# A change to a kernel

A Trainium2 kernel in raw Bass. Each change is traced through the code before it is run; then its result is given, and at the end why.

## The inputs

From the reference program:

~~~python
kernel_name = 'mk_seq_preln_d2_jaxref_r8_e4fa82'
~~~

The reference program's inputs, by name, type and shape:

~~~text
L0_attn_x: float32 [2, 1024, 256]
L0_attn_norm_w: float32 [256]
L0_attn_norm_b: float32 [256]
L0_attn_x_proj_w: float32 [256, 256]
L0_attn_dt_proj_w: float32 [256, 128]
L0_attn_dt_proj_b: float32 [256]
L0_attn_A_log: float32 [256, 64]
L0_attn_D_param: float32 [256]
L0_attn_out_proj_w: float32 [256, 256]
L0_ffn_Wg: float32 [256, 8]
L0_ffn_w1: float32 [8, 256, 1024]
L0_ffn_w2: float32 [8, 1024, 256]
L1_attn_Wq: float32 [256, 256]
L1_attn_bq: float32 [256]
L1_attn_Wk: float32 [256, 256]
L1_attn_bk: float32 [256]
L1_attn_Wv: float32 [256, 256]
L1_attn_bv: float32 [256]
L1_attn_Wo: float32 [256, 256]
L1_attn_bo: float32 [256]
L1_ffn_w_gate: float32 [1024, 256]
L1_ffn_w_up: float32 [1024, 256]
L1_ffn_w_down: float32 [256, 1024]
~~~

## The kernel

This version passes the check below. Parts that the changes do not touch are left out, as marked.

~~~python
from contextlib import ExitStack
from math import gcd
import numpy as np
import concourse.bass as bass
from concourse import mybir
P = 128
F32 = mybir.dt.float32
BF16 = mybir.dt.bfloat16
U32 = mybir.dt.uint32
ALU = mybir.AluOpType
ACT = mybir.ActivationFunctionType
AX = mybir.AxisListType
BATCH, SEQ, D = 2, 1024, 256
TOK = BATCH * SEQ
TILES = TOK // P
DH = D // P
RANK, STATE, CSPAN = 128, 64, 64
EXPERTS, FF = 8, 1024
CAP = -(-5 * TOK * 2 // (4 * EXPERTS))
SLOTS = EXPERTS * CAP
# ... lines 21 to 28 stand in the diff
        self.q, self.met = q, {}
    def wait_ge(self, sem, value):
        if value > self.met.get(id(sem), 0):
            self.q.wait_ge(sem, value)
            self.met[id(sem)] = value
class Tally:
    def __init__(self, sem):
        self.sem, self.n = sem, 0
    def up(self, by=1):
        self.n += by
        return by
class Kit:
    def __init__(self, nc, ctx):
        self.nc, self.ctx, self.named = nc, ctx, {}
        self.pe, self.act, self.dve = Queue(nc.tensor), Queue(nc.scalar), Queue(nc.vector)
        self.pool, self.sp = Queue(nc.gpsimd), Queue(nc.sync)
        psum = ctx.enter_context(nc.psum_tensor("psum", [P, 8 * 512], F32))
        self.psum = psum
        self.banks = [psum[:, 512 * i:512 * (i + 1)] for i in range(8)]
        self.products = [0] * 8
        self.dve_own = Tally(self.sem("dve_own"))
        self.act_own = Tally(self.sem("act_own"))
    def sem(self, name):
        if name not in self.named:
            self.named[name] = self.ctx.enter_context(self.nc.semaphore("s_" + name))
        return self.named[name]
    def sb(self, name, shape, dt=F32, ctx=None):
        return (ctx or self.ctx).enter_context(self.nc.sbuf_tensor(name, shape, dt))
    def dram(self, name, shape, dt=F32):
        return self.nc.dram_tensor(name, shape, dt).ap()
class BankTable:
    def __init__(self, k, banks, keys):
        self.of, count = {}, k.products
# ... lines 62 to 65 left out
        self.full = [k.sem(f"full{b}") for b in range(banks)]
        self.evac = [k.sem(f"evac{b}") for b in range(banks)]
        self.banks = k.banks
# ... lines 69 to 83 left out
T = 64
CHUNKS = TOK // T
CPB = SEQ // T
G = 16
GROUPS = P // G
ROWG = 4
RCH = P // ROWG
LAG = 2
S = 8
# ... lines 93 to 97 left out
def build(nc, a, out):
    with ExitStack() as ctx:
        k = Kit(nc, ctx)
        sem = k.sem
        s = dict(parts_d=k.dram("parts_d", [NP, DH, P, TOK], BF16),
# ... lines 103 to 106 left out
                 ident=k.sb("ident", [P, P]), eps=k.sb("eps", [P, 1]),
                 slots=k.sb("slots", [P, 2, TILES], U32), shared=k.sb("shared", [P, P * P // 2]),
# ... lines 109 to 113 left out
        k.pool.q.memset(s["one"][:, :], 1.0).then_inc(sem("ones"), 1)
        with ExitStack() as scan_ctx:
            sb = lambda name, shape, dt=F32: k.sb(name, shape, dt, scan_ctx)
            s |= dict(cmat=sb("cmat", [P, BATCH, CSPAN]), cstat=sb("cstat", [P, CSPAN, 32]),
                      rows=sb("rows", [P, 2, RCH, T], BF16), zero=sb("zero", [P, DX]),
                      xdiag=sb("xdiag", [P, 2, BLKS, S // 2, P, 2], BF16), bstat=sb("bstat", [P, 2, BLKS, P], BF16),
# ... lines 120 to 126 stand in the diff
           ("sum", 1), ("turn", 2), ("split", 1), ("project", 2), ("scale", 3), ("softplus", 2),
           ("sum", 2), ("turn", 3), ("split", 2), ("project", 3), ("softplus", 3), ("sum", 3), ("split", 3))
def prepare_products():
    for step, blk in PREPARE:
        if step == "turn":
# ... lines 132 to 139 left out
def load_rows(k, s, c):
# ... lines 141 to 144 left out
    for at in range(S):
        k.sp.q.dma_start(s["xdiag"][NP * DH * at:NP * DH * (at + 1), buf, :, at // 2].rearrange("r b d e -> r b (d e)"),
                         x_src[at]).then_inc(ld, 16)
    for dh in range(DH):
# ... lines 149 to 157 left out
def prepare(k, a, s):
    pe, act, dve, pool, sp, sem = k.pe, k.act, k.dve, k.pool, k.sp, k.sem
    ident = s["ident"]
    with ExitStack() as ctx:
        sb = lambda name, shape, dt=F32: k.sb(name, shape, dt, ctx)
# ... lines 163 to 168 left out
        for n in range(2):
            dt_parts.append(sb(f"dt_parts{n}", [P, 3, DH, 512], BF16))
            x_parts.append(sb(f"x_parts{n}", [P, 3, 8 * D + 2], BF16))
            if n == 0:
# ... lines 173 to 178 left out
                mom = sb("mom", [P, TILES, 2])
# ... lines 180 to 185 left out
        stats = sb("stats", [P, TILES, 6])
        sd = sb("sd", [P, 2, TILES])
        rstd = sb("rstd", [P, 2, TILES])
# ... lines 189 to 272 left out
        def on_act():
# ... lines 274 to 285 left out
            act.wait_ge(sem("ones"), 1)
# ... lines 287 to 290 left out
                act.q.activation(sd[:, 0, t], mom[:, t, 1], ACT.Sqrt, bias=s["eps"][:, 0:1]).then_inc(sem("p_sd"), 1)
                act.wait_ge(sem("p_var"), n + 1)
                act.q.activation(sd[:, 1, t], var[:, t], ACT.Sqrt, bias=s["eps"][:, 0:1]).then_inc(sem("p_sd"), 1)
            def turn(blk):
# ... lines 295 to 359 left out
        def on_dve():
            own = k.dve_own
            def settle():
                dve.wait_ge(own.sem, own.n)
# ... lines 364 to 404 left out
            def turn(blk):
# ... lines 406 to 476 left out
        def on_pe():
            pe.wait_ge(sem("consts"), 32)
            pe.wait_ge(sem("w_first"), 48)
            def turn(blk):
# ... lines 481 to 540 left out
TOTAL = CHUNKS * GROUPS
NB = 3
NR = 4
HS = 5
ZEROS = 4
CT = P // T
# ... lines 547 to 569 stand in the diff
    def stamp(name, *args):
        nonlocal z, open_z
        if name in Z_WRITE:
            open_z = True
            return (name, *args, z)
# ... lines 575 to 580 stand in the diff
            blk, steps = routing[0]
            if ending and any(name in Z_WRITE for name, *args in steps[0]):
                return
            for name, *args in steps.pop(0):
                yield stamp(name, blk, *args)
            if not steps:
                routing.pop(0)
    def finish(i, what):
        nonlocal ending
        if what == "yT":
# ... lines 591 to 605 stand in the diff
            if hand_on:
                while open_z:
                    yield from advance()
                yield stamp("first", c)
            yield ("stream", gi)
# ... lines 611 to 614 left out
        for _ in range(1 if c < CHUNKS - 2 else 3):
# ... lines 616 to 620 left out
        for at, what in TILE_END:
# ... lines 622 to 628 left out
        if gi == 2 * GROUPS + 2:
            yield ("load_epilogue", 1)
        if j == GROUPS // 2 and 4 <= c < 4 + 2 * ZEROS:
            yield ("zero_slots", c - 4)
        if gi == TOTAL - 1:
# ... lines 634 to 639 stand in the diff
    with ExitStack() as ctx:
# ... lines 641 to 649 stand in the diff
        u0 = sb("u0", [P, 2, P + 32])
        w_out = sb("w_out", [P, DH, D])
        skip = sb("skip_c", [P, 2, DH, P])
# ... lines 653 to 670 stand in the diff
        bank_y, bank_z = k.banks[6], k.banks[7]
        schedule = list(scan_schedule())
        x1_at = {c: z + 1 for kind, *x in schedule if kind == "resid" for c, z in (x,)}
        u0_at = {c: z + 1 for kind, *x in schedule if kind == "first_out" for c, z in (x,)}
        n_carried = lambda gi: gi + 1 - GROUPS * (gi // (GROUPS * CPB) + 1)
        half_slot = lambda c, half: (2 * c + half) % HS
        first_d = lambda j, half: 64 * (j // 4) + 32 * half + 8 * (j % 4)
        weights = ((w_out, "w_out", "w_out"),
                   (wg, "w_gate8", "route_w"),
                   (tri_f, "c_tri", "route_w"),
                   (erow, "c_erow", "route_w"),
# ... lines 682 to 687 stand in the diff
                if i >= 2:
                    sp.wait_ge(sem("projected"), i - 1)
                    sp.wait_ge(sem("z_free"), x1_at[i - 2])
# ... lines 691 to 694 left out
            for kind, *x in schedule:
                if kind == "load_parts":
                    c = x[0]
                    sp.wait_ge(sem("inputs"), GROUPS * (c - 1))
# ... lines 699 to 704 left out
                elif kind == "resid":
                    c = x[0]
                    sp.wait_ge(sem("z_free"), x1_at[c])
                    sp.q.dma_start(s["x1_d"][c * P:(c + 1) * P, :], x1o[:, c % NR, :]).then_inc(sem(f"x1_st{c % NR}"), 16)
                elif kind == "load_epilogue":
                    load_epilogue(x[0])
                elif kind == "load_weights":
                    for tile, name, done in weights:
                        sp.q.dma_start(tile[:, :, :], a[name]).then_inc(sem(done), 16)
# ... lines 714 to 725 left out
                elif kind == "load_experts":
                    sp.wait_ge(sem("inputs"), TOTAL)
                    for e in range(2):
                        for w, name in zip(expert_weights(s["shared"]), ("w1", "w2")):
# ... lines 730 to 735 stand in the diff
                pe.wait_ge(sem(f"rows_ld{c % 2}"), ROWS_LD * (c // 2 + 1))
                if gi:
                    pe.wait_ge(sem("exp"), 2 * gi)
# ... lines 739 to 745 left out
            def stream(gi):
# ... lines 747 to 753 left out
                if gi >= 2:
                    pe.wait_ge(sem("scan"), gi - 1)
# ... lines 756 to 762 left out
            def y(c, js):
                if js[0] == 0:
                    pe.wait_ge(sem("scan"), GROUPS * (c + 1))
                    if c >= CT:
                        pe.wait_ge(sem("y_out"), c // CT)
                    pe.wait_ge(sem("c_placed"), c // CPB + 1)
                first, last = sorted((half_slot(c, 0), half_slot(c, 1)))
# ... lines 770 to 778 left out
            def project_out(c, dh, z):
                if dh == 0:
                    pe.wait_ge(sem(f"skip_ld{c % 2}"), 16 * (c // 2 + 1))
                    pe.wait_ge(sem("w_out"), 16)
                    pe.wait_ge(sem("z_free"), z)
                pe.q.matmul(bank_z[:, 0:256], y_t[:, dh, :], w_out[:, dh, :], start=dh == 0, stop=False)
                ins = pe.q.matmul(bank_z[:, 0:256], skip[:, c % 2, dh, :], w_out[:, dh, :], start=False, stop=dh == 1)
# ... lines 786 to 792 stand in the diff
                elif kind == "y":
                    y(*x)
                elif kind == "first":
# ... lines 796 to 798 left out
                    pe.wait_ge(sem("z_free"), z)
                    pe.q.matmul(bank_z[:, 384:512], bstat[0:n, c % 2, 0, :], xdiag[0:n, c % 2, 0, 0, :, 0], start=True, stop=True
                                ).then_inc(sem("first"), 1)
                elif kind == "yT":
                    c, z = x
                    pe.wait_ge(sem("y_out"), c + 1)
                    pe.wait_ge(sem("z_free"), z)
                    for th in range(2):
                        ins = pe.q.transpose(bank_z[:, th * P:(th + 1) * P], y_sb[:, th, :], ident[:, :])
                    ins.then_inc(sem("yT"), 1)
# ... lines 809 to 812 left out
                elif kind == "tr":
                    blk, i, z = x
                    at = ROUTED[blk][0] % NR
                    pe.wait_ge(normed.sem, blk + 1)
                    pe.wait_ge(sem("route_w"), 64)
                    pe.wait_ge(sem("z_free"), z)
# ... lines 819 to 842 stand in the diff
                for half in range(2):
                    e = 2 * gi + half
                    act.wait_ge(sem("prod"), gi + 1)
                    if gi >= NB:
                        act.wait_ge(sem("scan"), gi - NB + 1)
                    act.q.activation(decay[:, gi % NB, 8 * half:8 * half + 8, :], per_d(bank_a[half]), ACT.Exp
                                     ).then_inc(sem("exp"), 1)
                if gi:
                    hand_on(gi - 1)
            def hand_on(gi):
                if gi // GROUPS % CPB:
                    act.wait_ge(sem("inputs"), gi + 1)
                    act.wait_ge(sem("carry_made"), 2 * n_carried(gi))
                    act.q.copy(per_d(bank_in[gi % 2])[:, :, 0], carry[:, gi % NB, :]).then_inc(sem("handed_on"), 1)
# ... lines 857 to 866 left out
            sds, exps, tiles, firsts = Tally(sem("r_mom")), Tally(sem("r_sub")), Tally(sem("r_xT")), Tally(sem("first"))
            for kind, *x in schedule:
# ... lines 869 to 873 left out
                elif kind == "first_out":
# ... lines 875 to 877 left out
                    if c >= 2:
                        act.wait_ge(sem("carry_made"), 2 * n_carried(GROUPS * (c - 1) - 1))
                    act.q.copy(u0[:, c % 2, 0:P], bank_z[:, 384:512]).then_inc(sem("z_free"), 1)
                elif kind == "y":
                    c, js = x
                    if js[0] == 0 and c % CPB == 0:
                        place_c(c // CPB)
                elif kind == "y_out":
                    i = x[0]
                    act.wait_ge(sem("y"), CT * (i + 1))
                    if i:
                        act.wait_ge(sem("yT"), i)
                    for th in range(CT):
                        for half in range(2):
                            at = half_slot(CT * i + th, half) > half_slot(CT * i + th, 1 - half)
# ... lines 893 to 895 left out
                    ins.then_inc(sem("y_out"), 1)
                elif kind == "yt":
                    c, z = x
                    act.wait_ge(sem("yT"), c + 1)
                    if c:
                        act.wait_ge(sem("projected"), c)
                    yts = bank_z[:, 0:256].rearrange("p (th t j) -> p th t j", th=2, j=2)
                    act.q.copy(y_t[:, 0, :].rearrange("p (th t) -> p th t", th=2), yts[:, :, :, 0])
                    act.q.copy(y_t[:, 1, :].rearrange("p (th t) -> p th t", th=2), yts[:, :, :, 1]
                               ).then_inc(sem("z_free"), 1)
                elif kind == "sd":
                    n = ROUTED[x[0]][1]
# ... lines 908 to 922 stand in the diff
                dve.wait_ge(own.sem, own.n)
            def stream(gi):
                if gi >= LAG:
                    scan(gi - LAG)
            def scan(gi):
# ... lines 928 to 932 left out
                if gi in (GROUPS, 2 * GROUPS):
                    dve.wait_ge(sem(f"parts_st{gi // GROUPS - 1}"), 2 * PARTS_ST)
                    dve.wait_ge(sem(f"x_st{gi // GROUPS - 1}"), 2 * X_ST - (X_LAST if gi > GROUPS else 0))
# ... lines 936 to 943 left out
                dve.q.tensor_tensor_scan(
                    out=h[:, half_slot(c, half), ch:ch + G, :].rearrange("p d t -> p (d t)"),
                    data0=decay[:, gi % NB, :, :].rearrange("p d t -> p (d t)"), data1=bank_in[gi % 2],
                    initial=0.0, op0=ALU.mult, op1=ALU.add).then_inc(sem("scan"), 1)
            def done(ins):
# ... lines 949 to 955 stand in the diff
                    continue
                if kind == "scan":
                    scan(*x)
                    continue
                if kind == "resid":
# ... lines 961 to 963 left out
                    if c >= NR:
                        dve.wait_ge(sem(f"x1_st{c % NR}"), 16 * (c // NR))
                    dve.wait_ge(sem("r_normed"), n_normed)
                    dve.q.tensor_tensor(x1o[:, c % NR, :], bank_z[:, 0:256], xres[:, c % 2, :], ALU.add
                                        ).then_inc(sem("z_free"), 1)
# ... lines 969 to 985 stand in the diff
                        ins = dve.q.bn_stats(stats[:, i, :], x1o[:, at + i, :])
                    done(ins)
                elif kind == "aggr":
                    settle()
                    for i in range(n):
# ... lines 991 to 998 stand in the diff
                    dve.wait_ge(sem("r_mom"), blk + 1)
                    if blk and at == 0:
                        dve.wait_ge(sem("scattered"), 32 * first)
                    for i in range(n):
                        ins = dve.q.tensor_scalar(xl[:, at + i, 0:D], x1o[:, at + i, :], mom[:, i, 0:1], rstd[:, i:i + 1],
                                                  ALU.subtract, ALU.mult)
                    ins.then_inc(sem("r_normed"), 1)
                    dve.wait_ge(sem("route_w"), 64)
# ... lines 1007 to 1100 stand in the diff
                    gi = x[0]
                    if gi == GROUPS * CPB // 4:
                        pool.wait_ge(sem("route_w"), 64)
                        pool.q.tensor_copy(tri[:, :, :], tri_f[:, :, :]).then_inc(sem("tri"), 1)
                    c, j = divmod(gi, GROUPS)
                    first = decay[:, gi % NB, :, 0]
                    pool.wait_ge(sem("exp"), 2 * gi + 2)
                    if c % CPB:
                        n, whole = n_carried(gi), carry[:, gi % NB, :]
                        half, ch = divmod(G * j, P // 2)
                        pool.wait_ge(sem("scan"), gi - GROUPS + 1)
# ... lines 1112 to 1115 left out
                        pool.wait_ge(sem("z_free"), u0_at[c])
# ... lines 1117 to 1119 left out
                        pool.q.tensor_tensor(whole.rearrange("p (h i) -> p h i", h=2), whole.rearrange("p (h i) -> p h i", h=2), own,
                                             ALU.add).then_inc(sem("carry_made"), 1)
                        pool.wait_ge(sem("carry_made"), 2 * n)
                    pool.q.memset(first, 0.0).then_inc(sem("carried"), 1)
                elif kind == "scatter":
# ... lines 1125 to 1131 stand in the diff
                    ).then_inc(sem("scattered"), 16)
            pool.wait_ge(sem("scattered"), 32 * TILES)
        on_sp()
# ... lines 1135 to 1142 left out
def experts(k, a, s, ctx, later):
    pe, act, dve, pool, sp, sem = k.pe, k.act, k.dve, k.pool, k.sp, k.sem
    sb = lambda name, shape, dt=F32: k.sb(name, shape, dt, ctx)
# ... lines 1146 to 1148 left out
    gate = sb("gate", [P, EXPERTS, ST])
# ... lines 1150 to 1154 left out
    ident = s["ident"]
# ... lines 1156 to 1168 left out
    def on_pe():
        def transposes(e):
            pe.wait_ge(sem(f"xd_ld{e % 2}"), 16 * (e // 2 + 1))
            for key in t_keys(e):
                _, _, dh, first, n = key
# ... lines 1174 to 1178 left out
        def up(e):
            weights_here(pe, e, "w1")
            for key in t_keys(e):
                pe.wait_ge(*table.is_evac(key))
            for key in u_keys(e):
                _, _, f, c = key
                pe.wait_ge(*table.is_free(key))
                for dh in range(DH):
                    ins = pe.q.matmul(table.bank(key)[:, 0:half_cap], w1[:, e % 2, dh, f * P:(f + 1) * P],
                                      xdt[:, e % 2, dh, c * half_cap:(c + 1) * half_cap], start=dh == 0, stop=dh == 1)
                ins.then_inc(*table.fulls(key))
# ... lines 1190 to 1206 left out
    def place(key):
        e = key[1]
        if key[0] == "t":
            _, _, dh, first, n = key
            return xdt[:, e % 2, dh, first * P:(first + n) * P], n * P
        if key[0] == "u":
            _, _, f, c = key
# ... lines 1214 to 1216 left out
        kind, e = key[0], key[1]
# ... lines 1218 to 1239 left out
    def on_dve():
        own = k.dve_own
        def done(ins):
            ins.then_inc(own.sem, own.up())
            dve.wait_ge(own.sem, own.n)
        def slot_info(e):
# ... lines 1246 to 1252 left out
            dve.q.tensor_tensor(gate[:, e, :], gate[:, e, :], col(GATE), ALU.add).then_inc(sem("slot_info"), 1)
# ... lines 1254 to 1302 left out
def rest(k, a, out, s):
    with ExitStack() as keep:
        sb = lambda name, shape, dt=F32: k.sb(name, shape, dt, keep)
# ... lines 1306 to 1311 left out
        def later():
            k.sp.q.dma_start(x1[:, :, :], s["x1_d"].rearrange("(i p) d -> p i d", p=P)).then_inc(k.sem("x1_ld"), 16)
            for name, tile in wts.items():
# ... lines 1315 to 1321 stand in the diff
BLOCKS = TILES // NT
PER_SEQ = TILES // BATCH
SECOND = [("ready", 0), ("tr", ("a", 0)), ("ready", 1),
          ("qkv", 0), ("tr", ("a", 1)), ("ready", 2), ("qkv", 1), ("bias", 0), ("bias", 1), ("heads", 0),
          ("tr", ("a", 2)), ("attend", 0), ("qkv", 2), ("ready", 3), ("attend", 1), ("ao", 0), ("tr", ("a", 3)),
# ... lines 1327 to 1348 left out
def second_layer(k, s, ctx, x1, wts, out):
    pe, act, dve, pool, sp, sem = k.pe, k.act, k.dve, k.pool, k.sp, k.sem
    sb = lambda name, shape, dt=F32: k.sb(name, shape, dt, ctx)
    ident, eps = s["ident"], s["eps"]
# ... lines 1353 to 1355 left out
    xl = sb("xl", [P, 2, NT, D])
    xt = sb("xt", [P, 2, DH, 512])
# ... lines 1358 to 1363 left out
    at = sb("at", [P, 2, 2, 512])
# ... lines 1365 to 1367 left out
    stats, mom = sb("l2_stats", [P, 2, TILES, 6]), sb("l2_mom", [P, 2, TILES, 2])
    sd, rstd = sb("l2_sd", [P, 2, TILES]), sb("l2_rstd", [P, 2, TILES])
    warm = sb("warm", [P, 1])
# ... lines 1371 to 1377 left out
    def placed(q):
        for i in range(2):
            q.wait_ge(sem(f"eo_st{i}"), 16 * ST * (EXPERTS // 2))
# ... lines 1381 to 1389 left out
    def on_dve():
# ... lines 1391 to 1394 left out
        def combine(blk):
            flat = lambda v: v.rearrange("p n d -> p (n d)")
            tiles = slice(NT * blk, NT * (blk + 1))
# ... lines 1398 to 1403 left out
        def norm(key):
            w, blk, no = int(key[0] == "m"), key[1], norm_no[key]
            tiles = tiles_of(blk)
# ... lines 1407 to 1511 left out
    def on_act():
# ... lines 1513 to 1515 left out
        def norm(key):
# ... lines 1517 to 1529 left out
        for step, x in SECOND:
# ... lines 1531 to 1536 left out
            elif step == "qkv":
                for hh in range(2):
                    key = ("q", x, hh)
                    act.wait_ge(*table.is_full(key))
                    act.q.activation(qt[:, hh, 512 * x:512 * (x + 1)], table.bank(key)[:, :], ACT.Relu,
                                     bias=s["bq"][:, hh:hh + 1]).then_inc(*table.evacs(key))
# ... lines 1543 to 1644 left out
    def on_sp():
        placed(sp)
        for blk in range(BLOCKS):
            if blk >= 2:
                sp.wait_ge(sem("x2"), NT * (blk - 1))
            for j in range(2):
                at = TOK * j + 512 * blk
                sp.q.dma_start(got[:, blk % 2, j, :, :], s["picked_d"][at:at + 512, :].rearrange("(n p) d -> p n d", p=P)
                               ).then_inc(sem(f"got{blk % 2}"), 16)
        for blk in range(BLOCKS):
# ... lines 1655 to 1667 left out
def lay_out(v):
# ... lines 1669 to 1673 left out
    proj = np.concatenate([dt_w, b_w, b_w, c_w, c_w])
# ... lines 1675 to 1718 left out
~~~

## The check

Each version is built for the chip and then run in the instruction-level simulator with its race detector on. The run must end, and the outputs must be finite and agree with the reference within bounds. A version can fail by a data race, a semaphore race, a deadlock, NaN or inf, wrong values, a read of memory that it has not written, or a refusal by the build. The simulator fills memory that was never written with NaN and refuses most reads of bytes that still belong to an earlier tile. The race detector takes semaphore waits and drains, with what follows from them, as order. Queue order serves between TensorE's matmuls and transposes, except in the row-tile case below; on another engine it does not order a compute instruction's write after an earlier compute instruction's read, whatever the distance. It also counts as data races, when nothing orders them, two engines on one PSUM bank and 32-partition quadrant, reads included; two matmuls from different row tiles of one tiling mode into one bank and quadrant; and two Pool instructions in which different Q7 cores both read or both write the same 16 partitions, the cores being counted from each operand's start partition. A wait on an engine's compute instruction covers its earlier compute instructions. Most reads of SBUF or PSUM bytes last written under another tensor's name are refused, padding included.

## Change 1, to the kernel above

~~~diff
--- before.py
+++ after.py
@@ -21,8 +21,8 @@
 ST = CAP // P
 FT = FF // P
 HEADS, DK = 16, 16
-TOKEN, TOP, GATE = D, D + 1, D + 2
-DX = D + 4
+TOKEN, TOP, GATE = D, D + 1, D + 3
+DX = D + 5
 EPS = 1e-5
 class Queue:
     def __init__(self, q):
@@ -120,7 +120,6 @@
                       astat=s["shared"][:, :].bitcast(BF16).rearrange("p (c m) -> p c m", m=P))
             prepare(k, a, s)
             selective_scan(k, a, s)
-            nc.all_engine_barrier()
         rest(k, a, out, s)
 PREPARE = (("moments", (0,)), ("scale", 0), ("turn", 0), ("moments", (1, 2, 3)), ("project", 0), ("scale", 1), ("softplus", 0),
            ("sum", 0), ("turn", 1), ("split", 0), ("project", 1), ("scale", 2), ("softplus", 1),
@@ -547,23 +546,21 @@
 Y_STEPS = ((0, 1, 2, 3), (), (4, 5, 6, 7), (), (8, 9, 10, 11), (), (12, 13, 14, 15))
 TILE_END = ((0, "y_out"), (2, "yT"), (3, "yt"), (4, "proj"), (4, "proj2"), (6, "resid"))
 ROUTED = ((0, 4), (4, 4), (8, 4), (12, 3), (15, 1))
+NORM = ("stats", "aggr", "sd", "rstd", "norm")
+CHOOSE = ("logit", "top", "index", "sub", "exp", "float", "hot", "ind")
+WEIGH = ("sum", "inv", "gate")
+SETTLE = ("pick", "where", "kept", "slot")
 def router_steps(blk):
     n = ROUTED[blk][1]
-    yield from ([("stats",)], [("aggr",)], [("sd",)], [], [("rstd",)], [("norm",)])
+    yield from ([(name,)] for name in NORM)
     for i in range(n):
-        yield ([("logit", i - 1)] if i else []) + [("tr", i)]
+        yield ([("mm", i - 1)] if i else []) + [("tr", i)]
         yield [("xt", i)]
-        yield [("mm", i)]
-    yield [("logit", n - 1)]
-    for name in ("max", "sub", "exp", "sum", "inv", "prob", "top", "index", "float", "hot", "ind", "rank", "place",
-                 "cum", "carry", "add", "kept", "base"):
-        yield [(name,)]
-    for j in range(2):
-        for name in ("pick", "where", "keep", "keeps", "gate", "slot"):
-            yield [(name, j)]
+    yield [("mm_last", n - 1)]
+    yield from ([(name,)] for name in (*CHOOSE, "rank", *WEIGH, *SETTLE, "count"))
     for i in range(n):
         yield [("scatter", i, j) for j in range(2)]
-Z_WRITE = {"tr": "xt", "mm": "logit", "rank": "place", "yT": "yt", "proj": "resid", "first": "first_out"}
+Z_WRITE = {"tr": "xt", "mm_last": "logit", "rank": "pick", "yT": "yt", "proj": "resid", "first": "first_out"}
 Z_DONE = {v: x for x, v in Z_WRITE.items()}
 def scan_schedule():
     routing, z, open_z, ending = [], 0, False, False
@@ -575,6 +572,8 @@
         if name in Z_DONE:
             open_z, z = False, z + 1
             return (name, *args, z - 1)
+        if name in ("mm", "proj2"):
+            return (name, *args, z)
         return (name, *args)
     def advance():
         if routing:
@@ -591,15 +590,15 @@
             while open_z:
                 yield from advance()
             ending = True
-        yield ("proj2", i, z) if what == "proj2" else stamp(what, i)
+        yield stamp(what, i)
         if what == "resid":
             ending = False
             if i + 2 < TILES:
                 yield ("load_epilogue", i + 2)
-            for b, (first, n) in enumerate(ROUTED):
+            for b, (first, n) in enumerate(ROUTED[:-2]):
                 if i == first + n - 1:
                     routing.append((b, list(router_steps(b))))
-    for gi in range(TOTAL + GROUPS + LAG + len(TILE_END)):
+    for gi in range(TOTAL + LAG):
         c, j = divmod(gi, GROUPS)
         if gi < TOTAL:
             hand_on = j == 0 and c % CPB
@@ -634,6 +633,30 @@
             yield ("load_experts",)
     while routing:
         yield from advance()
+    b3, b4 = len(ROUTED) - 2, len(ROUTED) - 1
+    early = [[("turn", b3), ("turned", b3)], [], []]
+    yield from ((name, b3) for name in NORM)
+    for js in (js for js in Y_STEPS if js):
+        yield ("y", CHUNKS - 1, js)
+        if js[-1] > 4:
+            yield from early.pop(0)
+    scores = [("score", b3, i) for i in range(ROUTED[b3][1])]
+    for _, what in TILE_END:
+        yield stamp(what, TILES - 1)
+        if what in ("y_out", "yT", "proj2"):
+            yield scores.pop(0)
+    yield from ((name, b4) for name in NORM)
+    yield from (("turn", b4), ("turned", b4), ("score", b4, 0))
+    yield from ((name, b3) for name in CHOOSE)
+    yield ("rank", b3)
+    yield from ((name, b4) for name in CHOOSE[:-1])
+    yield from ((name, b3) for name in WEIGH)
+    yield from ((name, b3) for name in (*SETTLE, "count"))
+    yield from (("scatter", b3, i, j) for i in range(ROUTED[b3][1]) for j in range(2))
+    yield (CHOOSE[-1], b4)
+    yield ("rank", b4)
+    yield from ((name, b4) for name in (*WEIGH, *SETTLE))
+    yield from (("scatter", b4, i, j) for i in range(ROUTED[b4][1]) for j in range(2))
 def selective_scan(k, a, s):
     pe, act, dve, pool, sp, sem = k.pe, k.act, k.dve, k.pool, k.sp, k.sem
     ident, eps, slots = s["ident"], s["eps"], s["slots"]
@@ -641,9 +664,9 @@
         sb = lambda name, shape, dt=F32: k.sb(name, shape, dt, ctx)
         h = sb("h", [P, HS, P // 2, T])
         x1o, xl = sb("x1o", [P, NR, D]), sb("r_xl", [P, NR, DX])
-        logit_, prob_, oh0_, oh1_, place_, kept_, tmp_, cum_, cs_, top_ = (
-            sb("r_" + n, [P, NR, EXPERTS]) for n in ("logit", "prob", "oh0", "oh1", "place", "kept", "tmp", "cum", "cs", "top"))
-        xt = sb("r_xt", [P, DH, P])
+        logit_, top_, less_, prob_ = (sb("r_" + n, [P, NR, EXPERTS]) for n in ("logit", "top", "less", "prob"))
+        hot_, own_ = sb("r_hot", [P, NR, 2, EXPERTS]), sb("r_own", [P, NR, 2, EXPERTS])
+        xt = sb("r_xt", [P, NR, DH, P])
         tri_f, tri = sb("r_tri_f", [P, 2, P]), sb("r_tri", [P, 2, P], BF16)
         decay = sb("decay", [P, NB, G, T])
         carry = sb("carry", [P, NB, G])
@@ -653,18 +676,17 @@
         xres = sb("xres", [P, 2, D])
         y_sb = sb("y_sb", [P, 2, P])
         y_t = sb("y_t", [P, DH, P])
-        e3 = [P, NR, EXPERTS]
         wg = sb("r_wg", [P, DH, EXPERTS])
         erow = sb("r_erow", [P, 2, EXPERTS])
         token = sb("r_token", [P, 1, TILES])
         stats, mom = sb("r_stats", [P, NR, 6]), sb("r_mom", [P, NR, 2])
         sd, rstd = sb("r_sd", [P, NR]), sb("r_rstd", [P, NR])
-        ind_ = sb("r_ind", e3, BF16)
-        top_i = sb("r_top_i", e3, U32)
-        top_f = sb("r_top_f", [P, NR, 2])
-        red_ = sb("r_red", [P, 3, NR])
-        ones = sb("r_ones", [P, NR])
-        before = sb("r_before", [P, EXPERTS])
+        warm = sb("r_warm", [P, 1])
+        ind_ = sb("r_ind", [P, NR, EXPERTS], BF16)
+        top_i = sb("r_top_i", [P, NR, EXPERTS], U32)
+        total, inv = sb("r_total", [P, NR]), sb("r_inv", [P, NR])
+        share_, where_, kept_, over_, at_ = (sb("r_" + n, [P, NR, 2]) for n in ("share", "where", "kept", "over", "at"))
+        here, before = sb("r_here", [P, EXPERTS]), sb("r_before", [P, EXPERTS], BF16)
         rows, xdiag, bstat, x_flat = s["rows"], s["xdiag"], s["bstat"], a["x"].rearrange("b s d -> (b s) d")
         bank_a = [k.banks[0], k.banks[1]]
         bank_in = [k.psum[:, 1024:2048], k.psum[:, 2048:3072]]
@@ -682,6 +704,11 @@
                    (token, "c_token", "route_w"))
         per_d = lambda bank: bank.rearrange("p (d t) -> p d t", t=T)
         flat = lambda t: t.rearrange("p i e -> p (i e)")
+        ends = {len(ROUTED) - 2: (3, 5), len(ROUTED) - 1: (4, 1)}
+        logits_at = lambda blk: k.banks[ends[blk][0]][:, 0:NR * EXPERTS] if blk in ends else bank_z[:, 320:320 + NR * EXPERTS]
+        ranks_at = lambda blk: k.banks[ends[blk][1]][:, 0:NR * EXPERTS] if blk in ends else bank_z[:, 256:256 + NR * EXPERTS]
+        turn_bank = lambda blk, i: k.banks[2 if blk == len(ROUTED) - 1 else i // 2][:, 256 * (i % 2):256 * (i % 2) + 256]
+        xt_at = lambda blk, i: NR - 1 if blk == len(ROUTED) - 1 else i
         def on_sp():
             def load_epilogue(i):
                 sp.wait_ge(sem(f"spill{i // 4 % 2}"), SPILL * (i // 8 + 1))
@@ -730,6 +757,7 @@
                             sp.q.dma_start(w[:, e], a[name][e]).then_inc(sem(f"w_expert{e}"), 16)
             for i in range(NR):
                 sp.wait_ge(sem(f"x1_st{i}"), 16 * (TILES // NR))
+            sp.wait_ge(sem("scattered"), 32 * TILES)
         def on_pe():
             def decays(gi):
                 c, j = divmod(gi, GROUPS)
@@ -786,7 +814,6 @@
                 if dh == 1:
                     ins.then_inc(sem("projected"), 1)
             normed = Tally(sem("r_normed"))
-            inds = Tally(sem("r_ind"))
             for kind, *x in schedule:
                 if kind == "stream":
                     stream(*x)
@@ -819,24 +846,42 @@
                     for dh in range(DH):
                         ins = pe.q.transpose(bank_z[:, dh * P:(dh + 1) * P], xl[:, at + i, dh * P:(dh + 1) * P], ident[:, :])
                     ins.then_inc(sem("r_xT"), 1)
-                elif kind == "mm":
-                    blk, i, z = x
-                    pe.wait_ge(sem("z_free"), z)
+                elif kind == "turn":
+                    blk = x[0]
+                    at = ROUTED[blk][0] % NR
+                    pe.wait_ge(sem("exp"), 2 * TOTAL)
+                    pe.wait_ge(sem("scan"), TOTAL)
+                    pe.wait_ge(normed.sem, blk + 1)
+                    for i in range(ROUTED[blk][1]):
+                        for dh in range(DH):
+                            ins = pe.q.transpose(turn_bank(blk, i)[:, dh * P:(dh + 1) * P],
+                                                 xl[:, at + i, dh * P:(dh + 1) * P], ident[:, :])
+                    ins.then_inc(sem("r_turn"), 1)
+                elif kind in ("mm", "mm_last", "score"):
+                    blk, i = x[0:2]
+                    if kind == "score":
+                        pe.wait_ge(sem("r_turned"), blk - len(ROUTED) + 3)
+                    else:
+                        pe.wait_ge(sem("z_free"), x[2])
                     for dh in range(DH):
-                        ins = pe.q.matmul(bank_z[:, 256:256 + EXPERTS], xt[:, dh, :], wg[:, dh, :],
-                                          start=dh == 0, stop=dh == 1)
-                    ins.then_inc(sem("r_logit"), 1)
+                        ins = pe.q.matmul(logits_at(blk)[:, EXPERTS * i:EXPERTS * (i + 1)], xt[:, xt_at(blk, i), dh, :],
+                                          wg[:, dh, :], start=dh == 0, stop=dh == 1)
+                    if i == ROUTED[blk][1] - 1:
+                        ins.then_inc(sem("r_logit"), 1)
                 elif kind == "rank":
-                    blk, z = x
-                    n3 = ROUTED[blk][1] * EXPERTS
-                    inds.up()
-                    pe.wait_ge(inds.sem, inds.n)
+                    blk, n = x[0], ROUTED[x[0]][1]
+                    if blk not in ends:
+                        pe.wait_ge(sem("z_free"), x[1])
+                    pe.wait_ge(sem("r_ind"), blk + 1)
                     pe.wait_ge(sem("tri"), 1)
-                    pe.wait_ge(sem("z_free"), z)
-                    ind = flat(ind_[:, 0:ROUTED[blk][1], :])
-                    pe.q.matmul(bank_z[:, 256:256 + n3], tri[:, 0, :], ind, start=True, stop=True)
-                    pe.q.matmul(bank_z[:, 320:320 + n3], tri[:, 1, :], ind, start=True, stop=True
-                                ).then_inc(sem("r_rank"), 1)
+                    pe.wait_ge(sem("r_count"), blk)
+                    ranks = ranks_at(blk)[:, 0:n * EXPERTS]
+                    pe.q.matmul(ranks, tri[:, 0, :], flat(ind_[:, 0:n, :]), start=True, stop=False)
+                    for i in range(n - 1):
+                        pe.q.matmul(ranks[:, EXPERTS * (i + 1):], tri[:, 1, :],
+                                    ind_[:, i, :].unsqueeze(1).broadcast_to([P, n - 1 - i, EXPERTS]), start=False, stop=False)
+                    pe.q.matmul(ranks, tri[:, 1, :], before[:, :].unsqueeze(1).broadcast_to([P, n, EXPERTS]),
+                                start=False, stop=True).then_inc(sem("r_rank"), 1)
         def on_act():
             wait_prepared(k, act)
             def stream(gi):
@@ -908,15 +953,23 @@
                     sds.up()
                     act.wait_ge(sds.sem, sds.n)
                     act.q.activation(sd[:, 0:n], mom[:, 0:n, 1], ACT.Sqrt, bias=eps[:, 0:1]).then_inc(sem("r_sd"), 1)
+                    if x[0] == len(ROUTED) - 1:
+                        act.q.activation(warm[:, :], eps[:, 0:1], ACT.Exp)
                 elif kind == "xt":
                     tiles.up()
                     act.wait_ge(tiles.sem, tiles.n)
-                    act.q.copy(xt[:, :, :].rearrange("p h t -> p (h t)"), bank_z[:, 0:2 * P]).then_inc(sem("z_free"), 1)
+                    act.q.copy(xt[:, x[1], :, :].rearrange("p h t -> p (h t)"), bank_z[:, 0:2 * P]).then_inc(sem("z_free"), 1)
+                elif kind == "turned":
+                    blk = x[0]
+                    act.wait_ge(sem("r_turn"), blk - len(ROUTED) + 3)
+                    for i in range(ROUTED[blk][1]):
+                        ins = act.q.copy(xt[:, xt_at(blk, i), :, :].rearrange("p h t -> p (h t)"), turn_bank(blk, i))
+                    ins.then_inc(sem("r_turned"), 1)
                 elif kind == "exp":
                     n = ROUTED[x[0]][1]
                     exps.up()
                     act.wait_ge(exps.sem, exps.n)
-                    act.q.activation(prob_[:, 0:n, :], logit_[:, 0:n, :], ACT.Exp).then_inc(sem("r_exp"), 1)
+                    act.q.activation(prob_[:, 0:n, :], less_[:, 0:n, :], ACT.Exp).then_inc(sem("r_exp"), 1)
         def on_dve():
             own = k.dve_own
             def settle():
@@ -949,7 +1002,6 @@
                 ins.then_inc(own.sem, own.up())
             wait_prepared(k, dve)
             n_normed = 0
-            logits, ranks, sds, exps = (Tally(sem(n)) for n in ("r_logit", "r_rank", "r_sd", "r_exp"))
             for kind, *x in schedule:
                 if kind == "stream":
                     stream(*x)
@@ -969,17 +1021,15 @@
                     continue
                 if kind in ("y", "y_out", "yT", "yt", "proj", "load_parts", "load_epilogue", "load_experts",
                             "load_weights", "zero_slots", "proj2", "first",
-                            "first_out"):
+                            "first_out", "tr", "xt", "mm", "mm_last", "turn", "turned", "score", "sd", "exp", "rank", "scatter"):
                     continue
                 blk, args = x[0], x[1:]
                 first, n = ROUTED[blk]
-                at, n3, b3 = first % NR, n * EXPERTS, [P, n, EXPERTS]
-                logit, prob, place, kept, tmp, cum, cs, top = (
-                    v[:, 0:n, :] for v in (logit_, prob_, place_, kept_, tmp_, cum_, cs_, top_))
-                hots = (oh0_[:, 0:n, :], oh1_[:, 0:n, :])
-                red, ind, tiles = red_[:, :, 0:n], ind_[:, 0:n, :], slice(first, first + n)
-                per_tile = lambda v: v.unsqueeze(2).broadcast_to(b3)
-                per_expert = lambda v: v.unsqueeze(1).broadcast_to(b3)
+                at, n3, tiles = first % NR, n * EXPERTS, slice(first, first + n)
+                logit, less, prob, top, hot, own_place, ind = (
+                    v[:, 0:n] for v in (logit_, less_, prob_, top_, hot_, own_, ind_))
+                share, where, kept, over, slot_at = (v[:, 0:n, :] for v in (share_, where_, kept_, over_, at_))
+                chosen, b4 = xl[:, at:at + n, TOP:TOP + 2], [P, n, 2, EXPERTS]
                 if kind == "stats":
                     dve.wait_ge(sem("z_free"), x1_at[first + n - 1])
                     for i in range(n):
@@ -991,8 +1041,7 @@
                         ins = dve.q.bn_aggr(mom[:, i, :], stats[:, i, :])
                     ins.then_inc(sem("r_mom"), 1)
                 elif kind == "rstd":
-                    sds.up()
-                    dve.wait_ge(sds.sem, sds.n)
+                    dve.wait_ge(sem("r_sd"), blk + 1)
                     done(dve.q.reciprocal(rstd[:, 0:n], sd[:, 0:n]))
                 elif kind == "norm":
                     settle()
@@ -1007,94 +1056,80 @@
                     dve.q.tensor_copy(xl[:, at:at + n, TOKEN], token[:, 0, tiles])
                     n_normed += 1
                 elif kind == "logit":
-                    logits.up()
-                    dve.wait_ge(logits.sem, logits.n)
-                    dve.q.tensor_copy(logit[:, args[0], :], bank_z[:, 256:256 + EXPERTS]).then_inc(sem("z_free"), 1)
-                    z_logit = args[1] + 1
-                elif kind == "max":
-                    dve.wait_ge(sem("z_free"), z_logit)
+                    dve.wait_ge(sem("r_logit"), blk + 1)
+                    ins = dve.q.tensor_copy(flat(logit), logits_at(blk)[:, 0:n3])
+                    if blk in ends:
+                        done(ins)
+                    else:
+                        ins.then_inc(sem("z_free"), 1)
+                        z_logit = args[-1] + 1
+                elif kind == "top":
+                    if blk in ends:
+                        settle()
+                    else:
+                        dve.wait_ge(sem("z_free"), z_logit)
                     dve.wait_ge(sem("tri"), 1)
-                    done(dve.q.tensor_reduce(red[:, 0, :], logit[:, :, :], AX.X, ALU.max))
-                elif kind == "sub":
-                    settle()
-                    dve.q.tensor_tensor(logit[:, :, :], logit[:, :, :], per_tile(red[:, 0, :]), ALU.subtract
-                                        ).then_inc(sem("r_sub"), 1)
-                elif kind == "sum":
-                    exps.up()
-                    dve.wait_ge(exps.sem, exps.n)
-                    done(dve.q.tensor_reduce(red[:, 1, :], prob[:, :, :], AX.X, ALU.add))
-                elif kind == "inv":
-                    settle()
-                    done(dve.q.reciprocal(red[:, 2, :], red[:, 1, :]))
-                elif kind == "prob":
-                    settle()
-                    done(dve.q.tensor_tensor(prob[:, :, :], prob[:, :, :], per_tile(red[:, 2, :]), ALU.mult))
-                elif kind == "top":
-                    settle()
                     for i in range(n):
-                        ins = dve.q.max(top[:, i, :], prob[:, i, :])
+                        ins = dve.q.max(top[:, i, :], logit[:, i, :])
                     done(ins)
                 elif kind == "index":
                     settle()
                     for i in range(n):
-                        ins = dve.q.max_index(top_i[:, i, :], top[:, i, :], prob[:, i, :])
+                        ins = dve.q.max_index(top_i[:, i, :], top[:, i, :], logit[:, i, :])
                     done(ins)
+                elif kind == "sub":
+                    dve.q.tensor_tensor(less, top, top[:, :, 0:1].broadcast_to([P, n, EXPERTS]), ALU.subtract
+                                        ).then_inc(sem("r_sub"), 1)
                 elif kind == "float":
                     settle()
-                    dve.q.tensor_copy(xl[:, at:at + n, TOP], top_i[:, 0:n, 0])
-                    done(dve.q.tensor_copy(top_f[:, 0:n, :], top_i[:, 0:n, 0:2]))
+                    done(dve.q.tensor_copy(chosen, top_i[:, 0:n, 0:2]))
                 elif kind == "hot":
                     settle()
-                    for j in range(2):
-                        ins = dve.q.tensor_tensor(hots[j], per_expert(erow[:, 0, :]), per_tile(top_f[:, 0:n, j]), ALU.is_equal)
-                    done(ins)
+                    done(dve.q.tensor_tensor(hot, erow[:, 0, :].unsqueeze(1).unsqueeze(1).broadcast_to(b4),
+                                             chosen.unsqueeze(3).broadcast_to(b4), ALU.is_equal))
                 elif kind == "ind":
                     settle()
-                    dve.q.tensor_tensor(ind[:, :, :], hots[0], hots[1], ALU.add).then_inc(sem("r_ind"), 1)
-                elif kind == "place":
-                    ranks.up()
-                    dve.wait_ge(ranks.sem, ranks.n)
-                    dve.q.tensor_copy(flat(cs), bank_z[:, 320:320 + n3])
-                    dve.q.tensor_copy(flat(place), bank_z[:, 256:256 + n3]).then_inc(sem("z_free"), 1)
-                    z_place = args[0] + 1
-                elif kind == "cum":
-                    dve.wait_ge(sem("z_free"), z_place)
-                    for e in range(EXPERTS):
-                        ins = dve.q.tensor_tensor_scan(out=cum[:, :, e], data0=ones[:, 0:n], data1=cs[:, :, e],
-                                                       initial=before[:, e:e + 1], op0=ALU.mult, op1=ALU.add)
-                    done(ins)
-                elif kind == "carry":
+                    dve.q.tensor_tensor(ind, hot[:, :, 0, :], hot[:, :, 1, :], ALU.add).then_inc(sem("r_ind"), 1)
+                elif kind == "sum":
+                    dve.wait_ge(sem("r_exp"), blk + 1)
+                    done(dve.q.tensor_reduce(total[:, 0:n], prob, AX.X, ALU.add))
+                elif kind == "inv":
                     settle()
-                    dve.q.tensor_copy(before[:, :], cum[:, n - 1, :])
-                    done(dve.q.tensor_tensor(tmp[:, :, :], cum[:, :, :], cs[:, :, :], ALU.subtract))
-                elif kind == "add":
+                    done(dve.q.reciprocal(inv[:, 0:n], total[:, 0:n]))
+                elif kind == "gate":
                     settle()
-                    done(dve.q.tensor_tensor(place[:, :, :], place[:, :, :], tmp[:, :, :], ALU.add))
+                    done(dve.q.tensor_tensor(share, prob[:, :, 0:2], inv[:, 0:n].unsqueeze(2).broadcast_to([P, n, 2]), ALU.mult))
+                elif kind == "pick":
+                    dve.wait_ge(sem("r_rank"), blk + 1)
+                    ranks = ranks_at(blk)[:, 0:n3].rearrange("p (i e) -> p i e", e=EXPERTS)
+                    ins = dve.q.tensor_tensor(own_place, hot, ranks.unsqueeze(2).broadcast_to(b4), ALU.mult)
+                    if blk in ends:
+                        done(ins)
+                    else:
+                        ins.then_inc(sem("z_free"), 1)
+                        z_pick = args[0] + 1
+                elif kind == "where":
+                    if blk in ends:
+                        settle()
+                    else:
+                        dve.wait_ge(sem("z_free"), z_pick)
+                    done(dve.q.tensor_reduce(where, own_place, AX.X, ALU.add))
                 elif kind == "kept":
                     settle()
-                    done(dve.q.tensor_scalar(kept[:, :, :], place[:, :, :], float(CAP), None, ALU.is_lt))
-                elif kind == "base":
-                    settle()
-                    done(dve.q.tensor_tensor(place[:, :, :], place[:, :, :], per_expert(erow[:, 1, :]), ALU.add))
-                elif kind in ("pick", "keep"):
-                    settle()
-                    done(dve.q.tensor_tensor(tmp[:, :, :], hots[args[0]], place[:, :, :] if kind == "pick" else kept[:, :, :],
-                                             ALU.mult))
-                elif kind in ("where", "keeps"):
-                    settle()
-                    done(dve.q.tensor_reduce(red[:, int(kind == "keeps"), :], tmp[:, :, :], AX.X, ALU.add))
-                elif kind == "gate":
-                    settle()
-                    dve.q.tensor_tensor(xl[:, at:at + n, GATE + args[0]], top[:, :, args[0]], red[:, 1, :], ALU.mult)
-                    done(dve.q.scalar_tensor_tensor(red[:, 2, :], red[:, 0, :], float(-SLOTS), red[:, 1, :], ALU.add,
-                                                    ALU.mult))
+                    dve.q.tensor_scalar(kept, where, float(CAP), None, ALU.is_lt)
+                    dve.q.tensor_scalar(over, where, float(CAP), float(SLOTS), ALU.is_ge, ALU.mult)
+                    done(dve.q.scalar_tensor_tensor(slot_at, chosen, float(CAP), where, ALU.mult, ALU.add))
                 elif kind == "slot":
                     settle()
-                    dve.q.tensor_scalar(slots[:, args[0], tiles], red[:, 2, :], float(SLOTS), None, ALU.add
+                    dve.q.tensor_tensor(xl[:, at:at + n, GATE:GATE + 2], share, kept, ALU.mult)
+                    dve.q.tensor_tensor(slots[:, :, tiles].rearrange("p j t -> p t j"), slot_at, over, ALU.add
                                         ).then_inc(sem("r_slot"), 1)
+                elif kind == "count":
+                    done(dve.q.tensor_reduce(here[:, :], ind.rearrange("p i e -> p e i"), AX.X, ALU.add))
+                    settle()
+                    dve.q.tensor_tensor(before[:, :], before[:, :], here[:, :], ALU.add).then_inc(sem("r_count"), 1)
         def on_pool():
             wait_prepared(k, pool)
-            pool.q.memset(ones[:, :], 1.0)
             pool.q.memset(before[:, :], 0.0)
             for kind, *x in schedule:
                 if kind == "stream":
@@ -1125,7 +1160,7 @@
                     blk, i, j = x
                     first, t = ROUTED[blk][0], ROUTED[blk][0] + i
                     pool.wait_ge(sem("zeros"), 16 * ZEROS)
-                    pool.wait_ge(sem("r_slot"), 2 * blk + 2)
+                    pool.wait_ge(sem("r_slot"), blk + 1)
                     pool.q.indirect_dma_start(
                         out=s["disp_d"], out_offset=bass.IndirectOffsetOnAxis(ap=slots[:, j, t:t + 1], axis=0),
                         in_=xl[:, first % NR + i, :], in_offset=None, bounds_check=SLOTS - 1, oob_is_err=False
@@ -1315,7 +1350,6 @@
                 k.sp.q.dma_start(tile[tuple(slice(None) for _ in tile.shape)], a[name]).then_inc(k.sem("w_rest"), 16)
         with ExitStack() as ctx:
             experts(k, a, s, ctx, later)
-            k.nc.all_engine_barrier()
         with ExitStack() as ctx:
             second_layer(k, s, ctx, x1, wts, out)
 NT = 4
~~~

### Trace

1. Hunks in order.
- Constants: GATE becomes D+3 and DX becomes D+5, so TOP covers columns 257 and 258 and GATE covers 259 and 260.
- The barrier after `selective_scan` goes.
- `router_steps` is rebuilt from NORM, CHOOSE, WEIGH and SETTLE. `Z_WRITE` gains `mm_last`, and `rank` now pairs with `pick`.
- `scan_schedule`: only blocks 0..2 go through `routing`. Blocks b3=(12,3) and b4=(15,1) get a hand-written tail, and the loop shortens to TOTAL+LAG.
- Tiles: `less_`, `hot_`, `own_`, a four-row `xt`, bf16 `before`, `here` and others are new.
- Bank maps: logits of b3/b4 go to banks 3/4, ranks to banks 5/1, turns to banks 0,1/2.
- SP gets a final wait on `scattered`.
- PE: `turn`, `score` and the new `rank`. ACT: `turned`, `warm`, and exp from `less_` to `prob_`. DVE: the new chain.
- Pool: the `ones` memset goes, and `r_slot` counts one per block.
- The barrier after `experts` goes.

2. Columns. Does `chosen = xl[:, at:at + n, TOP:TOP + 2]` touch the gates? It covers 257 and 258; `GATE:GATE + 2` covers 259 and 260; DX is 261. There is no overlap. The lines of `slot_info` that consume them are mostly left out.

3. First barrier. Who now protects the scan buffers from the experts? SP ends with `sp.wait_ge(sem("scattered"), 32 * TILES)`. The last scatter waits `r_slot` 5, which is b4's `slot`, the final DVE instruction. Behind it stand `r_rank` 5 (PE) and `r_exp` 5 (ACT). Loads that SP issues afterwards are therefore ordered behind all engines. PE's expert transposes wait for `xd_ld`. Other first accesses in `experts` are not printed.

4. Second barrier. `placed` waits `eo_st0` and `eo_st1`, and SP calls it first. Whether every other engine waits before its first write is in lines left out.

5. Counting. CAP is 640 and SLOTS is 5120. `slot_at` = expert*640 + where, and `over` adds 5120 when where >= 640, so a dropped row exceeds `SLOTS - 1` and is skipped. `before` holds per-partition counts of at most 16, exact in bf16, summed across partitions by `tri[:, 1, :]`. Its memset precedes the Pool copy that signals `tri`, and PE waits on that. `count` writes `before` after `pick` has waited `r_rank`, and the next rank waits `r_count` ≥ blk. For b4 that is 4, supplied by blocks 0..3, whose last `count` comes earlier in DVE order. This closes both the order and a possible deadlock.

6. Operands. `hot` uses [P,n,2,8] patterns, three free dimensions. `pick` has one PSUM input. Rank outputs are at most 32 columns. `here` is F32, so the reduction is not low precision. No refusal is visible.

7. Tail banks. `turn` waits `exp` 2*TOTAL and `scan` TOTAL, so banks 0..5 are free of the scan. b3 turns land in banks 0,0,1; logits are in bank 3 while ACT copies from banks 0 and 1. Rank b3 goes to bank 5 and rank b4 to bank 1, after `turned`. `r_turned` thresholds are 1 and 2. No collision appears.

8. Per-block buffers across the tail. The tail order on the queues is: `CHOOSE` b3, `rank` b3, `CHOOSE[:-1]` b4, `WEIGH` b3, `SETTLE` b3, `count` b3, scatters, `ind` b4. Do b3 and b4 use different rows? The DVE code takes `v[:, 0:n] for v in (logit_, less_, prob_, top_, hot_, own_, ind_)`. For b3 n=3, rows 0..2; for b4 n=1, row 0. `at` (0 and 3) separates only `xl`, and `xt_at` separates only `xt`. Row 0 of the others is shared.

9. `less_` row 0. ACT at exp b3 reads `less_[:, 0:3, :]` after `r_sub` 4. DVE at sub b4 writes `less_[:, 0:1]`. What has DVE waited for in between? float, hot and ind of b3 only `settle` on `dve_own`. logit b4 waits `r_logit` 5, from PE's score b4, which waits `r_turned` 2. On ACT, `turned` b4 stands before exp b3 in the schedule, so that wait does not cover exp b3. top and index b4 settle on DVE's own count, and the `tri` wait is old. The first DVE wait on `r_exp` 4 is sum b3, after sub b4. Nothing orders the write after ACT's read: an ACT read against a DVE write of the same SBUF bytes.

10. `prob_` row 0. ACT at exp b4 waits `r_sub` 5 and writes `prob_[:, 0:1]`. DVE at sum b3 waits only `r_exp` 4 (`blk + 1`) and reads `prob_[:, 0:3]`. ACT's fifth exp is free to run beside that read, and beside gate b3, unless it happens to be finished. A second unordered pair, also certain to be present.

11. `hot_` row 0. hot b4 overwrites tile 12's one-hot before pick b3 reads it. This is ordered on DVE, since pick waits `r_rank` 4 and the settles stand before it, so it is not a race but a wrong pick: tile 12 would take ranks at tile 15's experts. Values would be wrong too.

12. Other shared rows. `mom` and `sd` b4 are written after rstd and norm b3 have consumed them: rstd b3 waits `r_sd` 4, and aggr b4 settles. `top_i` b3 is read by float b3, which hot b3 settles on before index b4. `ind_` b4 comes after count b3, and rank b3 is already waited for. These hold.

13. Weighing. No earlier build refusal, hang or unwritten read shows in the printed lines. The `less_` conflict between sub b4 and exp b3 exists on every schedule, since no wait joins them, followed by `prob_`. The wrong values from `hot_` would be seen only after the detector has spoken. The forecast is a data race on the router's row 0 between ACT and DVE.

Verdict before the run: it fails with a data race (chance of passing: 3 in 100).

### Result

The version failed with a data race.

~~~text
RaceCondition: Single-core race (core 0)
WRITE(r_less) without proper synchronization with prior op READ(r_less) which is Activation instruction #981, but this WRITE is only synchronized with Activation instructions through #980.
Prior Instruction I-3454 : ACT Activation wait:S[s_r_sub]>=4 out=[dt.float32@r_prob_set:[[32, 128], [1, 24]]] in=[dt.float32@r_less_set:[[32, 128], [1, 24]], 0, 1, 0] func=ActivationFunctionType.Exp  update:S[s_r_exp]++1
Current Instruction I-15926 : DVE TensorTensor out=[dt.float32@r_less_set:[[32, 128], [1, 8]]] in=[dt.float32@r_top_set:[[32, 128], [1, 8]], dt.float32@r_top_set:[[32, 128], [8, 1], [0, 8]]] op=AluOpType.subtract  update:S[s_r_sub]++1
~~~

## Trying a fix

Step 9 found it: Activation #981, reading 24 `r_less` elements after `s_r_sub` 4, is block 3's `exp`; I-15926, writing 8, is block 4's `sub`. Rows from `at` also cure steps 10 and 11; a wait would leave `hot_` overwritten.

~~~diff
--- before.py
+++ after.py
@@ -871,4 +871,5 @@
                 elif kind == "rank":
                     blk, n = x[0], ROUTED[x[0]][1]
+                    at = ROUTED[blk][0] % NR
                     if blk not in ends:
                         pe.wait_ge(sem("z_free"), x[1])
@@ -877,8 +878,8 @@
                     pe.wait_ge(sem("r_count"), blk)
                     ranks = ranks_at(blk)[:, 0:n * EXPERTS]
-                    pe.q.matmul(ranks, tri[:, 0, :], flat(ind_[:, 0:n, :]), start=True, stop=False)
+                    pe.q.matmul(ranks, tri[:, 0, :], flat(ind_[:, at:at + n, :]), start=True, stop=False)
                     for i in range(n - 1):
                         pe.q.matmul(ranks[:, EXPERTS * (i + 1):], tri[:, 1, :],
-                                    ind_[:, i, :].unsqueeze(1).broadcast_to([P, n - 1 - i, EXPERTS]), start=False, stop=False)
+                                    ind_[:, at + i, :].unsqueeze(1).broadcast_to([P, n - 1 - i, EXPERTS]), start=False, stop=False)
                     pe.q.matmul(ranks, tri[:, 1, :], before[:, :].unsqueeze(1).broadcast_to([P, n, EXPERTS]),
                                 start=False, stop=True).then_inc(sem("r_rank"), 1)
@@ -967,8 +968,9 @@
                     ins.then_inc(sem("r_turned"), 1)
                 elif kind == "exp":
-                    n = ROUTED[x[0]][1]
+                    first, n = ROUTED[x[0]]
+                    at = first % NR
                     exps.up()
                     act.wait_ge(exps.sem, exps.n)
-                    act.q.activation(prob_[:, 0:n, :], less_[:, 0:n, :], ACT.Exp).then_inc(sem("r_exp"), 1)
+                    act.q.activation(prob_[:, at:at + n, :], less_[:, at:at + n, :], ACT.Exp).then_inc(sem("r_exp"), 1)
         def on_dve():
             own = k.dve_own
@@ -1028,5 +1030,5 @@
                 at, n3, tiles = first % NR, n * EXPERTS, slice(first, first + n)
                 logit, less, prob, top, hot, own_place, ind = (
-                    v[:, 0:n] for v in (logit_, less_, prob_, top_, hot_, own_, ind_))
+                    v[:, at:at + n] for v in (logit_, less_, prob_, top_, hot_, own_, ind_))
                 share, where, kept, over, slot_at = (v[:, 0:n, :] for v in (share_, where_, kept_, over_, at_))
                 chosen, b4 = xl[:, at:at + n, TOP:TOP + 2], [P, n, 2, EXPERTS]
~~~

Block 3 keeps rows 0 to 2 and block 4 takes row 3 of `less_`, `prob_`, `hot_` and `ind_`, on every engine that touches them. Row 3 was last used by block 2, whose readers DVE has waited for through `r_exp` 3 and `r_rank` 3. No tile grows and no count changes. The remaining risk is a fault in the experts or the second layer, whose first accesses after the removed barriers are largely left out. Chance of passing: 77 in 100.

The patched version passed the check.

The run confirms the cure: the blocks now use separate rows, no wait was added, and no printed overlap or part of the change was given up. It was not run on a chip. The edits ran together, so none is proven alone; steps 10 and 11 had no failing run of their own. `share_`, `where_`, `kept_`, `over_` and `at_` still start at row 0, which is ordered by the settle in `count` b3: it stands before `gate` b4, which rewrites `share_`, and before `SETTLE` b4, which rewrites the others.

## Why change 1 failed

The check's rule decides: between two engines only waits and drains, with what follows from them, are order. For blocks that go through `routing`, one block finishes before the next starts, so its `sum` had waited for its `exp` before the next `sub` rewrote the row.

A chip is exposed too: the Trainium skill's big-picture page calls unsynchronised concurrent access to one memory a real hazard. Whether `exp` b3 would actually lose there is not run.

The trace in hindsight. The forecast was right, and step 9 decided it.

Step 8 has one false phrase: "`at` (0 and 3) separates only `xl`". It also indexes `x1o[:, at + i, :]`; the shared row 0 of the scratch tiles stands.

The conflicts of steps 10 (`prob_`) and 11 (`hot_`) follow from the code, but the detector stopped before either could show. The patched version has neither.

Steps 3 and 4 left the removal of the barriers open on left-out lines. The patched version keeps both removals and passes, so this check finds no fault in them.

To carry over. When a schedule starts to interleave two blocks that formerly ran one after the other, check each scratch tile's rows for both blocks, and for each reuse check that the earlier block's last read comes before the rewrite, and that a wait or a drain, or what follows from one, orders the two.
